# A change to a kernel

A Trainium2 kernel in raw Bass for eight cores. Each change is traced through the code before it is run; then its result is given, and at the end why.

## The inputs

From the reference program:

~~~python
kernel_name = 'mk_recurrent_d1_jaxref_1024_0486b5'
def setup_inputs(seed: int = 0):
    np.random.seed(seed)
    _w = jnp.asarray
    def _L0_attn_setup():
        import jax, jax.numpy as jnp
        import numpy as np
        NUM_HEADS = 16
        USE_MASKING = True
        NEG_INF = -1000000000.0
        key = jax.random.key(seed)
        k1, k2 = jax.random.split(key)
        B, S, D = (2, 2048, 1024)
        x = jax.random.normal(k1, (B, S, D), dtype=jnp.float32)
        qkv_weights = jax.random.normal(k2, (D, 3 * D), dtype=jnp.float32) * (1.0 / np.sqrt(D))
        return {'x': x, 'qkv_weights': qkv_weights}
    _L0_attn_in = _L0_attn_setup()
    def _L0_ffn_setup():
        import jax, jax.numpy as jnp
        import numpy as np
        B, S, IN, OUT = (4, 8192, 1024, 1024)
        EPS = 1e-06
        def _xla_quantized_matmul(x2d, weight_q, weight_scale):
            amax = jnp.max(jnp.abs(x2d), axis=-1, keepdims=True)
            x_scale = jnp.maximum(amax, EPS) / 127.0
            x_q = jnp.clip(jnp.round(x2d / x_scale), -128, 127).astype(jnp.int8)
            acc = jax.lax.dot_general(x_q, weight_q, (((1,), (1,)), ((), ())), preferred_element_type=jnp.int32)
            return acc.astype(jnp.float32) * x_scale * weight_scale[None, :]
        key = jax.random.key(seed)
        k1, k2, k3, k4 = jax.random.split(key, 4)
        x = jax.random.normal(k1, (B, S, IN), dtype=jnp.float32)
        weight_q = jax.random.randint(k2, (OUT, IN), -128, 128, dtype=jnp.int32).astype(jnp.int8)
        weight_scale = jax.random.uniform(k3, (OUT,), dtype=jnp.float32, minval=0.001, maxval=0.01)
        bias = jax.random.normal(k4, (OUT,), dtype=jnp.float32) * 0.01
        return {'x': x, 'weight_q': weight_q, 'weight_scale': weight_scale, 'bias': bias}
    _L0_ffn_in = _L0_ffn_setup()
    _d = {
        "L0_attn_x": _L0_attn_in["x"],
        "L0_attn_qkv_weights": _L0_attn_in["qkv_weights"],
        "L0_ffn_weight_q": _L0_ffn_in["weight_q"],
        "L0_ffn_weight_scale": _L0_ffn_in["weight_scale"],
        "L0_ffn_bias": _L0_ffn_in["bias"],
    }
    _x0 = _d["L0_attn_x"]
    _d["L0_attn_x"] = jax.random.normal(jax.random.fold_in(jax.random.key(seed), 1), (4, 4096, 1024), dtype=_x0.dtype)
    del _x0
    return _d
~~~

## The kernel

This version passes the check below.

~~~python
import numpy as np
import ml_dtypes
import concourse.bass as bass
import concourse.mybir as mybir
from contextlib import ExitStack
from concourse.bass_utils import run_bass_kernel_spmd
F32 = mybir.dt.float32
BF16 = mybir.dt.bfloat16
I8 = mybir.dt.int8
AF = mybir.ActivationFunctionType
ALU = mybir.AluOpType
AX = mybir.AxisListType
D = 1024
DL = 512
NPAIR = 4
TC = 512
EPS_LN = 1e-5
EPS_Q = 1e-6
INV127 = 1.0 / 127.0
MAGIC = 12582912.0
NE = 7
VLAG = 4
LAG, HOLD = 3, 2
class Plan:
    def __init__(self, NT, NC):
        self.NT, self.NC = NT, NC
        self.seq = []
        CH = list(range(NC - 1, -1, -1))
        self.units = [(c, P, jb) for c in CH for P in range(NPAIR) for jb in range(4 * c + 4)]
        self.group = {(c, P): n for n, (c, P) in enumerate((c, P) for c in CH for P in range(NPAIR))}
        self.first_part()
        self.second_part()
        self.place = {}
        count = {}
        for e in self.seq:
            kind = e[0]
            if kind in ("q", "f") and e[-1] < 7:
                continue
            key = e[:-1] if kind in ("q", "f") else e
            for name in (kind,) + (("bank",) if kind in ("q", "f", "xt") else ()):
                self.place[name, key] = count.get(name, 0)
                count[name] = count.get(name, 0) + 1
        self.ngroup = len(self.group)
    def at(self, *key):
        return self.place[key[0], key]
    def bank(self, *key):
        return self.place["bank", key]
    def first_part(self):
        NT, add = self.NT, self.seq.append
        early = {NT - 8: ("pl", NT - 4), NT - 6: ("pn", NT - 4), NT - 5: ("pm", NT - 4),
                 NT - 4: ("pq", NT - 4), NT - 7: ("pl", NT - 3), NT - 3: ("pn", NT - 3),
                 NT - 2: ("pm", NT - 3)}
        self.early = set(early.values())
        for e in (("load", 0), ("load", 1), ("wk",), ("load", 2), ("load", 3), ("stats", 0),
                  ("stats", 1), ("cast",), ("norm", 0), ("norm", 1), ("wv",), ("stats", 2), ("tr", 0)):
            add(e)
        for i in range(NT):
            if i == 6:
                add(("wq",))
            if i == 10:
                add(("cst",))
            if i + 1 < NT:
                add(("tr", i + 1))
            add(("kk", i))
            if i + 2 < NT:
                add(("norm", i + 2))
            if i >= VLAG:
                add(("vv", i - VLAG))
            if i + 4 < NT:
                add(("load", i + 4))
            if i >= 1:
                add(("scat", i - 1))
            if i + 3 < NT:
                add(("stats", i + 3))
            if i in early:
                add(early[i])
            if i == NT - 2:
                for k in range(8):
                    add(("q", self.NC - 1, 0, k))
        add(("scat", NT - 1))
        for i in range(NT - VLAG, NT - 2):
            add(("vv", i))
    def steps(self):
        NT, NC, units = self.NT, self.NC, self.units
        at_unit = {x: n for n, x in enumerate(units)}
        order = []
        for c in range(NC - 1, -1, -1):
            qs = [("q", c, f) for f in range(1, 4)] + [None] if c == NC - 1 else \
                 [("q", c, f) for f in range(4)]
            for j in range(4):
                order.append(("xt", 4 * c + j))
                if qs[j]:
                    order.append(qs[j])
                order.append(("f", 4 * c + j))
        steps = []
        for s in order:
            if s[0] == "xt":
                at, i = len(steps), s[1]
                steps.append({"e": s, "w": 2.0, "side": [], "by": len(units)})
                for ahead, kind in ((24, "pl"), (18, "pn"), (14, "pm"), (8, "pq")):
                    if (kind, i) not in self.early and not (i == NT - 4):
                        steps[max(0, at - ahead)]["side"].append((kind, i))
                continue
            if s[0] == "q":
                by = at_unit[s[1], s[2], 0] - 2
            else:
                by = at_unit[s[1] // 4, 0, 4 * (s[1] // 4) + 3] - 5
            steps += [{"e": s + (k,), "w": 1.0, "side": [], "by": by} for k in range(8)]
        for n in range(len(steps) - 2, -1, -1):
            steps[n]["by"] = min(steps[n]["by"], steps[n + 1]["by"])
        return steps
    def second_part(self):
        NU, units, seq = len(self.units), self.units, self.seq
        steps = self.steps()
        have = {e[:-1] for e in seq if e[0] == "q"}
        gated = set()
        later = []
        room = []
        for c, P, jb in units:
            jj = jb - 4 * c
            room.append((1.0, 0.5, 0.0, 0.0)[jj] if jj > 0 else 1.0)
        now = {"u": 0, "n": 0}
        def due(upto):
            for item in [it for it in later if it[0] <= upto]:
                later.remove(item)
                kind, i = item[1]
                seq.append(item[1])
                if kind == "th":
                    later.append((now["u"] + 2, ("gm", i)))
                else:
                    gated.add(i)
        def step():
            s = steps[now["n"]]
            now["n"] += 1
            seq.extend(s["side"])
            e = s["e"]
            if e[0] == "f" and e[-1] == 7:
                while later:
                    due(later[0][0])
            seq.append(e)
            if e[0] == "q" and e[-1] == 7:
                have.add(e[:-1])
            if e[0] == "f" and e[-1] == 7:
                later.append((now["u"] + 4, ("th", e[1])))
        def pace(u):
            most, w, r, v = 0.0, 0.0, 0.0, u
            for s in steps[now["n"]:]:
                while v < s["by"] and v < NU:
                    r += room[v]
                    v += 1
                w += s["w"]
                most = max(most, w / max(r, 0.5))
            return most
        def av(u):
            c, P, jb = units[u]
            seq.append(("av", u))
            if jb == 4 * c + 3:
                n = self.group[c, P]
                seq.append(("norm_o", n))
                while any(4 * c + j not in gated for j in range(4)):
                    if later:
                        due(later[0][0])
                    else:
                        step()
                seq.append(("out", n))
        pend = []
        for _ in range(9):
            step()
        credit = 0.0
        for u, (c, P, jb) in enumerate(units):
            now["u"] = u
            while ("q", c, P) not in have:
                step()
            if jb == min(2, 4 * c + 1):
                seq.append(("res", self.group[c, P]))
            seq.append(("sc", u))
            pend.append(u)
            if u < 2:
                seq.append(("vv", self.NT - 2 + u))
            due(u)
            if not (units[pend[0]][2] == 0 and len(pend) <= LAG + HOLD):
                for _ in range(2):
                    if len(pend) > LAG:
                        av(pend.pop(0))
            credit += room[u] * pace(u)
            while now["n"] < len(steps) and credit >= steps[now["n"]]["w"]:
                credit -= steps[now["n"]]["w"]
                step()
        while pend:
            av(pend.pop(0))
def build_program(S=4096):
    NT = S // 128
    NC = S // TC
    G = S // 64
    plan = Plan(NT, NC)
    units = plan.units
    NG = plan.ngroup
    chunk_pair = {n: cp for cp, n in plan.group.items()}
    nc = bass.Bass("TRN2", target_bir_lowering=False)
    x_h = nc.dram_tensor("x", [S, D], F32, kind="ExternalInput").ap()
    xr_h = nc.dram_tensor("xr", [S, DL], F32, kind="ExternalInput").ap()
    wq_h = nc.dram_tensor("wq", [D, DL], F32, kind="ExternalInput").ap()
    wk_h = nc.dram_tensor("wk", [D, DL], F32, kind="ExternalInput").ap()
    wv_h = nc.dram_tensor("wv", [D, DL], F32, kind="ExternalInput").ap()
    w8_h = nc.dram_tensor("w8", [D, DL], I8, kind="ExternalInput").ap()
    wsc_h = nc.dram_tensor("wsc", [DL], F32, kind="ExternalInput").ap()
    bia_h = nc.dram_tensor("bia", [DL], F32, kind="ExternalInput").ap()
    idb_h = nc.dram_tensor("idb", [128, 128], BF16, kind="ExternalInput").ap()
    out_h = nc.dram_tensor("out", [S, DL], F32, kind="ExternalOutput").ap()
    stack = ExitStack()
    def sb(name, shape, dt, st=stack):
        return st.enter_context(nc.sbuf_tensor(name, shape, dt))
    def ps(name, shape, dt):
        return stack.enter_context(nc.psum_tensor(name, shape, dt))
    def sem(name):
        return stack.enter_context(nc.semaphore(name))
    kT = sb("kT", [128, NPAIR, S], BF16)
    v_aug = sb("v_aug", [128, NT, 8, 65], BF16)
    xnT = sb("xnT", [128, NC, 8, TC], BF16)
    Wq = sb("Wq", [128, 8, DL], BF16)
    w8s = sb("w8s", [128, 8, DL], BF16)
    idb = sb("idb_s", [128, 128], BF16)
    nhalf = sb("nhalf", [128, 1], F32)
    mv = sb("mv", [128, NT, 2], F32)
    bnst = sb("bnst", [128, 2, 12], F32)
    vpe = sb("vpe", [128, 2], F32)
    rstd = sb("rstd", [128, NT], F32)
    nmr = sb("nmr", [128, NT], F32)
    amx = sb("amx", [128, NT], F32)
    qinv = sb("qinv", [128, NT], F32)
    xsc = sb("xsc", [128, NT], F32)
    linv = sb("linv", [128, 2, 4], F32)
    wscB = sb("wscB", [128, DL], F32)
    biaB = sb("biaB", [128, DL], F32)
    qlast = sb("qlast", [128, NPAIR, TC], BF16)
    x2 = [sb(f"x2_{i}", [128, D], F32) for i in range(2)]
    xqb = sb("xqb", [128, D], BF16)
    xqT = [sb(f"xqT{i}", [128, 8, 128], BF16) for i in range(2)]
    first = ExitStack()
    Wk = sb("Wk", [128, 8, DL], BF16, first)
    Wv = sb("Wv", [128, 8, DL], BF16, first)
    Wkv = Wk[:].rearrange("p k (q h d) -> p k q h d", q=NPAIR, h=2)
    xst = [sb(f"xst{i}", [128, D], F32, first) for i in range(4)]
    xnb = [sb(f"xnb{i}", [128, D], BF16, first) for i in range(2)]
    first.close()
    wkst = [w[:].rearrange("p k f -> p (k f)").bitcast(F32).rearrange("p (k f) -> p k f", f=DL)
            for w in (Wq, w8s)]
    eT = [sb(f"eT{i}", [128, 1024], BF16) for i in range(NE)]
    glast = sb("glast", [128, 4, DL], BF16)
    qT = [xnT[:, c + 1, 0:4, :] for c in range(NC - 1)] + [qlast[:]]
    gB = [xnT[:, c + 1, 4:8, :] for c in range(NC - 1)] + [glast[:]]
    z1 = sb("z1", [128, DL], F32)
    th = sb("th", [128, DL], F32)
    on = sb("on", [128, 4, 128], F32)
    xres = [sb(f"xres{i}", [128, 4, 128], F32) for i in range(2)]
    outs = [sb(f"outs{i}", [128, 4, 128], F32) for i in range(2)]
    sT = [ps(f"sT{i}", [128, 1024], F32) for i in range(2)]
    O = ps("O", [128, 1024], F32)
    pm = [ps(f"pm{i}", [128, 512], F32) for i in range(2)]
    Ov = O[:].rearrange("p (h x) -> p h x", h=2)[:, :, 0:260].rearrange(
        "p h (t e) -> p h t e", e=65)
    s_wk = [sem(f"wk_in{j}") for j in range(4)]
    s_wv, s_wq, s_w8 = (sem(n) for n in ("wv_in", "wq_in", "w8_in"))
    s_wkc = [sem("act_wk"), sem("pool_wk")]
    s_cst, s_id = sem("const_in"), sem("ident_in")
    s_x = [sem(f"x_in{i}") for i in range(4)]
    s_x2 = [sem(f"x2_in{i}") for i in range(2)]
    s_xr = [sem(f"xr_in{i}") for i in range(2)]
    s_st = [sem(f"out_at{i}") for i in range(2)]
    s_half, s_ones = sem("pool_nhalf"), sem("dve_ones")
    s_bn, s_agg = sem("dve_bnstats"), sem("dve_aggr")
    s_vpe, s_rst, s_nmr = sem("pool_vpe"), sem("pool_rstd"), sem("pool_nmr")
    s_xn, s_tr, s_xT = sem("act_xn"), sem("pe_tr"), sem("dve_xnT")
    s_k, s_v, s_vev = sem("pe_k"), sem("pe_v"), sem("act_v")
    s_sca = sem("dve_scatter")
    s_pn, s_pmx, s_pq1, s_pq = sem("pool_xn"), sem("dve_max"), sem("dve_quant1"), sem("dve_quant")
    s_bank, s_free = sem("pe_bank"), sem("dve_bank")
    s_z, s_th, s_gate = sem("pool_z"), sem("act_tanh"), sem("dve_gate")
    s_sc, s_exp, s_msk, s_av = sem("pe_scores"), sem("act_exp"), sem("pool_mask"), sem("pe_av")
    s_li, s_O, s_on, s_res = sem("dve_linv"), sem("dve_O"), sem("dve_on"), sem("pool_out")
    def weights(dst, src):
        return dict(out=dst[:], in_=src.rearrange("(kk p) f -> p kk f", p=128))
    def rows(h, c, P):
        return h[TC * c:TC * c + TC, 128 * P:128 * P + 128].rearrange("(t p) d -> p t d", p=128)
    def diagonal(u):
        c, P, jb = units[u]
        return jb - 4 * c
    masked = {}
    for u in range(len(units)):
        if diagonal(u) >= 0:
            masked[u] = len(masked)
    def staged(j):
        return wkst[j // 2][:, 2 * (j % 2):2 * (j % 2) + 2, :]
    def sync_program(s):
        for e in plan.seq:
            if e[0] == "wk":
                for j in range(4):
                    s.dma_start(out=staged(j), in_=wk_h[256 * j:256 * j + 256, :].rearrange(
                        "(kk p) f -> p kk f", p=128)).then_inc(s_wk[j], 16)
            elif e[0] == "load":
                i = e[1]
                if i >= 4:
                    s.wait_ge(s_xn, i - 3)
                    s.wait_ge(s_agg, i - 3)
                s.dma_start(out=xst[i % 4][:], in_=x_h[128 * i:128 * i + 128, :]).then_inc(s_x[i % 4], 16)
            elif e[0] == "pl":
                i, n = e[1], plan.at(*e)
                if n >= 2:
                    s.wait_ge(s_pq, n - 1)
                s.dma_start(out=x2[n % 2][:], in_=x_h[128 * i:128 * i + 128, :]).then_inc(s_x2[n % 2], 16)
            elif e[0] == "res":
                n = e[1]
                if n == 0:
                    s.wait_ge(s_sca, NT)
                if n >= 2:
                    s.wait_ge(s_res, n - 1)
                s.dma_start(out=xres[n % 2][:], in_=rows(xr_h, *chunk_pair[n])).then_inc(s_xr[n % 2], 16)
            elif e[0] == "out":
                n = e[1]
                s.wait_ge(s_res, n + 1)
                s.dma_start(out=rows(out_h, *chunk_pair[n]), in_=outs[n % 2][:]).then_inc(s_st[n % 2], 16)
        s.wait_ge(s_st[0], 16 * (NG // 2))
        s.wait_ge(s_st[1], 16 * (NG // 2))
    def pool_program(g):
        g.memset(nhalf[:], -0.5).then_inc(s_half, 1)
        for e in plan.seq:
            if e[0] == "cast":
                for j in (1, 3):
                    g.wait_ge(s_wk[j], 16)
                    g.tensor_copy(Wk[:, 2 * j:2 * j + 2, :], staged(j)).then_inc(s_wkc[1], 1)
            elif e[0] == "wv":
                g.dma_start(**weights(Wv, wv_h)).then_inc(s_wv, 16)
            elif e[0] == "wq":
                for h in (0, 1):
                    g.wait_ge(s_wkc[h], 2)
                g.dma_start(**weights(Wq, wq_h)).then_inc(s_wq, 16)
                g.dma_start(**weights(w8s, w8_h)).then_inc(s_w8, 16)
            elif e[0] == "stats":
                i = e[1]
                b = i % 2
                g.wait_ge(s_agg, i + 1)
                g.tensor_scalar_add(vpe[:, b:b + 1], mv[:, i, 1:2], EPS_LN).then_inc(s_vpe, 1)
                if i == 0:
                    g.wait_ge(s_half, 1)
                g.wait_ge(s_vpe, i + 1)
                g.tensor_tensor(rstd[:, i:i + 1], vpe[:, b:b + 1], nhalf[:], ALU.pow).then_inc(s_rst, 1)
                g.wait_ge(s_rst, i + 1)
                g.tensor_scalar(nmr[:, i:i + 1], mv[:, i, 0:1], rstd[:, i:i + 1], -1.0,
                                ALU.mult, ALU.mult).then_inc(s_nmr, 1)
            elif e[0] == "pn":
                i, n = e[1], plan.at(*e)
                g.wait_ge(s_x2[n % 2], 16 * (n // 2 + 1))
                g.wait_ge(s_nmr, i + 1)
                g.tensor_scalar(x2[n % 2][:], x2[n % 2][:], rstd[:, i:i + 1], nmr[:, i:i + 1],
                                ALU.mult, ALU.add).then_inc(s_pn, 1)
            elif e[0] == "f" and e[2] == 7:
                n = plan.at("f", e[1])
                g.wait_ge(s_free, plan.bank("f", e[1]) + 1)
                g.tensor_tensor(z1[:], z1[:], biaB[:], ALU.add).then_inc(s_z, 1)
            elif e[0] == "sc" and e[1] in masked:
                u = e[1]
                o = 128 * diagonal(u)
                dg = eT[u % NE][:].rearrange("p (b n) -> p b n", b=2)[:, :, o:o + 128]
                g.wait_ge(s_exp, u + 1)
                g.affine_select(dg, dg, [[0, 2], [1, 128]], ALU.is_ge, 0.0, base=0,
                                channel_multiplier=-1).then_inc(s_msk, 1)
            elif e[0] == "out":
                n = e[1]
                b = n % 2
                g.wait_ge(s_on, n + 1)
                g.wait_ge(s_xr[b], 16 * (n // 2 + 1))
                if n >= 2:
                    g.wait_ge(s_st[b], 16 * (n // 2))
                g.tensor_tensor(outs[b][:], on[:], xres[b][:], ALU.add).then_inc(s_res, 1)
    def vector_program(v):
        v.memset(v_aug[:, :, :, 64:65], 2.0).then_inc(s_ones, 1)
        for e in plan.seq:
            if e[0] == "stats":
                i = e[1]
                b = i % 2
                v.wait_ge(s_x[i % 4], 16 * (i // 4 + 1))
                for h in (0, 1):
                    v.bn_stats(bnst[:, b, 6 * h:6 * h + 6],
                               xst[i % 4][:, 512 * h:512 * h + 512]).then_inc(s_bn, 1)
                v.wait_ge(s_bn, 2 * i + 2)
                v.bn_aggr(mv[:, i, :], bnst[:, b, :]).then_inc(s_agg, 1)
            elif e[0] == "tr":
                i = e[1]
                c, j = i // 4, i % 4
                v.wait_ge(s_tr, i + 1)
                v.tensor_copy(xnT[:, c, :, 128 * j:128 * j + 128],
                              pm[i % 2][:].bitcast(BF16).rearrange("p (k f) -> p k f", k=8)
                              ).then_inc(s_xT, 1)
            elif e[0] == "scat":
                i = e[1]
                kd = kT[:, :, :].rearrange("p q (d m) -> p q d m", m=G)
                v.wait_ge(s_k, i + 1)
                v.tensor_copy(kd[:, :, :, 2 * i:2 * i + 2], sT[i % 2][:, 0:512].rearrange(
                    "p (m q d) -> p q d m", m=2, q=NPAIR)).then_inc(s_sca, 1)
            elif e[0] == "pm":
                i, n = e[1], plan.at(*e)
                col = slice(i, i + 1)
                v.wait_ge(s_pn, n + 1)
                v.reduce_max(amx[:, col], x2[n % 2][:], AX.X, apply_absolute_value=True).then_inc(s_pmx, 1)
                v.wait_ge(s_pmx, 4 * n + 1)
                v.tensor_scalar_max(amx[:, col], amx[:, col], EPS_Q).then_inc(s_pmx, 1)
                v.wait_ge(s_pmx, 4 * n + 2)
                v.tensor_scalar_mul(xsc[:, col], amx[:, col], INV127)
                v.reciprocal(qinv[:, col], amx[:, col]).then_inc(s_pmx, 1)
                v.wait_ge(s_pmx, 4 * n + 3)
                v.tensor_scalar_mul(qinv[:, col], qinv[:, col], 127.0).then_inc(s_pmx, 1)
            elif e[0] == "pq":
                i, n = e[1], plan.at(*e)
                v.wait_ge(s_pmx, 4 * n + 4)
                v.tensor_scalar(x2[n % 2][:], x2[n % 2][:], qinv[:, i:i + 1], MAGIC,
                                ALU.mult, ALU.add).then_inc(s_pq1, 1)
                v.wait_ge(s_pq1, n + 1)
                if n >= 1:
                    v.wait_ge(s_bank, plan.bank("xt", prepared[n - 1]) + 1)
                v.tensor_scalar_sub(xqb[:], x2[n % 2][:], MAGIC).then_inc(s_pq, 1)
            elif e[0] == "xt":
                i, n, b = e[1], plan.at(*e), plan.bank(*e)
                v.wait_ge(s_bank, b + 1)
                v.tensor_copy(xqT[n % 2][:], pm[b % 2][:].bitcast(BF16).rearrange(
                    "p (k f) -> p k f", k=8)).then_inc(s_free, 1)
            elif e[0] == "q" and e[3] == 7:
                c, f, b = e[1], e[2], plan.bank(*e[:3])
                v.wait_ge(s_bank, b + 1)
                v.tensor_scalar_mul(qT[c][:, f, :], pm[b % 2][:], 0.125).then_inc(s_free, 1)
            elif e[0] == "f" and e[2] == 7:
                i, n, b = e[1], plan.at(*e[:2]), plan.bank(*e[:2])
                v.wait_ge(s_bank, b + 1)
                if n == 0:
                    v.wait_ge(s_vev, NT)
                    v.wait_ge(s_cst, 32)
                else:
                    v.wait_ge(s_gate, n)
                v.scalar_tensor_tensor(z1[:], pm[b % 2][:], xsc[:, i:i + 1], wscB[:],
                                       ALU.mult, ALU.mult).then_inc(s_free, 1)
            elif e[0] == "gm":
                i, n = e[1], plan.at(*e)
                v.wait_ge(s_th, n + 1)
                v.scalar_tensor_tensor(gB[i // 4][:, i % 4, :], th[:], 1.0, z1[:],
                                       ALU.add, ALU.mult).then_inc(s_gate, 1)
            elif e[0] == "norm_o":
                n = e[1]
                c, P = chunk_pair[n]
                v.wait_ge(s_av, ends[n] + 1)
                v.reciprocal(linv[:], Ov[:, :, :, 64]).then_inc(s_li, 1)
                v.wait_ge(s_li, n + 1)
                if n >= 1:
                    v.wait_ge(s_res, n)
                v.tensor_tensor(on[:].rearrange("p t (h e) -> p h t e", h=2), Ov[:, :, :, 0:64],
                                linv[:].unsqueeze(3).to_broadcast([128, 2, 4, 64]),
                                ALU.mult).then_inc(s_O, 1)
            elif e[0] == "out":
                n = e[1]
                c, P = chunk_pair[n]
                v.wait_ge(s_O, n + 1)
                v.wait_ge(s_gate, plan.at("gm", 4 * c + 3) + 1)
                v.tensor_tensor(on[:], on[:], gB[c][:, :, 128 * P:128 * P + 128],
                                ALU.mult).then_inc(s_on, 1)
    def scalar_program(a):
        a.dma_start(out=idb[:], in_=idb_h).then_inc(s_id, 16)
        for e in plan.seq:
            if e[0] == "cast":
                for j in (0, 2):
                    a.wait_ge(s_wk[j], 16)
                    a.activation(Wk[:, 2 * j:2 * j + 2, :], staged(j), AF.Copy).then_inc(s_wkc[0], 1)
            elif e[0] == "cst":
                a.dma_start(out=wscB[:], in_=wsc_h.partition_broadcast(128)).then_inc(s_cst, 16)
                a.dma_start(out=biaB[:], in_=bia_h.partition_broadcast(128)).then_inc(s_cst, 16)
            elif e[0] == "norm":
                i = e[1]
                if i >= 2:
                    a.wait_ge(s_tr, i - 1)
                a.wait_ge(s_nmr, i + 1)
                a.activation(xnb[i % 2][:], xst[i % 4][:], AF.Identity, bias=nmr[:, i:i + 1],
                             scale=rstd[:, i:i + 1]).then_inc(s_xn, 1)
            elif e[0] == "vv":
                i = e[1]
                a.wait_ge(s_v, i + 1)
                a.activation(v_aug[:, i, :, 0:64], O[:, 512 * (i % 2):512 * (i % 2) + 512].rearrange(
                    "p (h e) -> p h e", h=8), AF.Copy).then_inc(s_vev, 1)
            elif e[0] == "th":
                n = plan.at(*e)
                a.wait_ge(s_z, n + 1)
                a.activation(th[:], z1[:], AF.Tanh, scale=0.5).then_inc(s_th, 1)
            elif e[0] == "sc":
                u = e[1]
                o = 128 * max(0, diagonal(u))
                a.wait_ge(s_sc, u + 1)
                a.activation(eT[u % NE][:].rearrange("p (b n) -> p b n", b=2)[:, :, o:512],
                             sT[u % 2][:].rearrange("p (b n) -> p b n", b=2)[:, :, o:512],
                             AF.Exp).then_inc(s_exp, 1)
    def tensor_program(t):
        def bank_free(b):
            if b >= 2:
                t.wait_ge(s_free, b - 1)
            else:
                t.wait_ge(s_xT, NT - 1 + b)
        exps = 0
        for e in plan.seq:
            if e[0] == "tr":
                i = e[1]
                pv = pm[i % 2][:].bitcast(BF16)
                if i == 0:
                    t.wait_ge(s_id, 16)
                if i >= 2:
                    t.wait_ge(s_xT, i - 1)
                t.wait_ge(s_xn, i + 1)
                for k in range(8):
                    ins = t.transpose(pv[:, 128 * k:128 * k + 128],
                                      xnb[i % 2][:, 128 * k:128 * k + 128], idb[:])
                ins.then_inc(s_tr, 1)
            elif e[0] == "kk":
                i = e[1]
                c, j = i // 4, i % 4
                if i == 0:
                    for h in (0, 1):
                        t.wait_ge(s_wkc[h], 2)
                if i >= 2:
                    t.wait_ge(s_sca, i - 1)
                t.wait_ge(s_xT, i + 1)
                for m in (0, 1):
                    for k in range(8):
                        for h in (0, 1):
                            ins = t.matmul(
                                sT[i % 2][64 * h:64 * h + 64, 256 * m:256 * m + 256],
                                xnT[:, c, k, 128 * j + 64 * m:128 * j + 64 * m + 64],
                                Wkv[:, k, :, h, :], start=(k == 0), stop=(k == 7))
                ins.then_inc(s_k, 1)
            elif e[0] == "vv":
                i = e[1]
                c, j = i // 4, i % 4
                vp = O[:, 512 * (i % 2):512 * (i % 2) + 512]
                if i == 0:
                    t.wait_ge(s_wv, 16)
                if i >= 2:
                    t.wait_ge(s_vev, i - 1)
                for k in range(8):
                    ins = t.matmul(vp, xnT[:, c, k, 128 * j:128 * j + 128], Wv[:, k, :],
                                   start=(k == 0), stop=(k == 7))
                ins.then_inc(s_v, 1)
            elif e[0] == "xt":
                n, b = plan.at(*e), plan.bank(*e)
                pv = pm[b % 2][:].bitcast(BF16)
                bank_free(b)
                t.wait_ge(s_pq, n + 1)
                for k in range(8):
                    ins = t.transpose(pv[:, 128 * k:128 * k + 128],
                                      xqb[:, 128 * k:128 * k + 128], idb[:])
                ins.then_inc(s_bank, 1)
            elif e[0] == "q":
                c, f, k = e[1:]
                b = plan.bank("q", c, f)
                if k == 0:
                    bank_free(b)
                    if b == 0:
                        t.wait_ge(s_wq, 16)
                        t.wait_ge(s_xT, NT)
                ins = t.matmul(pm[b % 2][:], Wq[:, k, 128 * f:128 * f + 128], xnT[:, c, k, :],
                               start=(k == 0), stop=(k == 7))
                if k == 7:
                    ins.then_inc(s_bank, 1)
            elif e[0] == "f":
                i, k = e[1:]
                b, n = plan.bank("f", i), plan.at("f", i)
                if k == 0:
                    if n == 0:
                        t.wait_ge(s_w8, 16)
                    t.wait_ge(s_free, max(b - 1, plan.bank("xt", i) + 1))
                ins = t.matmul(pm[b % 2][:], xqT[plan.at("xt", i) % 2][:, k, :], w8s[:, k, :],
                               start=(k == 0), stop=(k == 7))
                if k == 7:
                    ins.then_inc(s_bank, 1)
            elif e[0] == "sc":
                u = e[1]
                c, P, jb = units[u]
                o = 128 * max(0, diagonal(u))
                if u == 0:
                    t.wait_ge(s_sca, NT)
                if u >= 2 and u - 1 > exps:
                    t.wait_ge(s_exp, u - 1)
                    exps = u - 1
                if jb == 0:
                    t.wait_ge(s_free, plan.bank("q", c, P) + 1)
                for h in (0, 1):
                    ins = t.matmul(sT[u % 2][:, 512 * h + o:512 * h + 512],
                                   kT[64 * h:64 * h + 64, P, 128 * jb:128 * jb + 128],
                                   qT[c][64 * h:64 * h + 64, P, o:512], start=True, stop=True)
                ins.then_inc(s_sc, 1)
            elif e[0] == "av":
                u = e[1]
                c, P, jb = units[u]
                if u in masked:
                    t.wait_ge(s_msk, masked[u] + 1)
                elif u + 1 > exps:
                    t.wait_ge(s_exp, u + 1)
                    exps = u + 1
                if u == 0:
                    t.wait_ge(s_vev, NT)
                    t.wait_ge(s_ones, 1)
                elif jb == 0:
                    t.wait_ge(s_O, plan.group[c, P])
                for h in (0, 1):
                    for it in range(max(0, diagonal(u)), 4):
                        ins = t.matmul(
                            O[:, 512 * h + 65 * it:512 * h + 65 * it + 65],
                            eT[u % NE][:, 512 * h + 128 * it:512 * h + 128 * it + 128],
                            v_aug[:, jb, 2 * P + h, :],
                            start=(jb == 0 and it == 0), stop=(jb == 4 * c + it),
                            skip_group_check=True)
                ins.then_inc(s_av, 1)
    prepared = [e[1] for e in plan.seq if e[0] == "pq"]
    ends = [max(u for u, (c, P, jb) in enumerate(units) if (c, P) == chunk_pair[n]) for n in range(NG)]
    with nc.Block() as block:
        @block.sync
        def _(s):
            sync_program(s)
        @block.gpsimd
        def _(g):
            pool_program(g)
        @block.vector
        def _(v):
            vector_program(v)
        @block.scalar
        def _(s):
            scalar_program(s)
        @block.tensor
        def _(t):
            tensor_program(t)
    stack.close()
    return nc
_NC_CACHE = {}
def _get_nc(S):
    if S not in _NC_CACHE:
        _NC_CACHE[S] = build_program(S)
    return _NC_CACHE[S]
def kernel(L0_attn_x, L0_attn_qkv_weights, L0_ffn_weight_q, L0_ffn_weight_scale,
           L0_ffn_bias):
    x = np.asarray(L0_attn_x)
    W = np.asarray(L0_attn_qkv_weights)
    w8 = np.asarray(L0_ffn_weight_q)
    wsc = np.asarray(L0_ffn_weight_scale)
    bia = np.asarray(L0_ffn_bias)
    B, S, D_ = x.shape
    assert D_ == D
    ident_b = np.eye(128, dtype=ml_dtypes.bfloat16)
    nc = _get_nc(S)
    in_maps = []
    for c in range(8):
        b, half = c // 2, c % 2
        hs = DL * half
        in_maps.append({
            "x": np.ascontiguousarray(x[b]),
            "xr": np.ascontiguousarray(x[b][:, hs:hs + DL]),
            "wq": np.ascontiguousarray(W[:, hs:hs + DL]),
            "wk": np.ascontiguousarray(W[:, D + hs:D + hs + DL]),
            "wv": np.ascontiguousarray(W[:, 2 * D + hs:2 * D + hs + DL]),
            "w8": np.ascontiguousarray(w8[hs:hs + DL, :].T),
            "wsc": np.ascontiguousarray(wsc[hs:hs + DL]),
            "bia": np.ascontiguousarray(bia[hs:hs + DL]),
            "idb": ident_b,
        })
    res = run_bass_kernel_spmd(nc, in_maps, core_ids=list(range(8)))
    out = np.empty((B, S, D), dtype=np.float32)
    for c in range(8):
        b, half = c // 2, c % 2
        out[b][:, DL * half:DL * half + DL] = np.asarray(res.results[c]["out"])
    return out
~~~

## The check

Each version is built for the chip and then run in the instruction-level simulator with its race detector on. The run must end, and the outputs must be finite and agree with the reference within bounds. A version can fail by a data race, a semaphore race, a deadlock, NaN or inf, wrong values, a read of memory that it has not written, or a refusal by the build. The simulator fills memory that was never written with NaN and refuses most reads of bytes that still belong to an earlier tile.

## Change 1, to the kernel above

~~~diff
--- before.py
+++ after.py
@@ -21,6 +21,7 @@
 NE = 7
 VLAG = 4
 LAG, HOLD = 3, 2
+NL = NPAIR
 class Plan:
     def __init__(self, NT, NC):
         self.NT, self.NC = NT, NC
@@ -151,10 +152,14 @@
                 w += s["w"]
                 most = max(most, w / max(r, 0.5))
             return most
+        last = len(self.group) - 1
         def av(u):
             c, P, jb = units[u]
             seq.append(("av", u))
-            if jb == 4 * c + 3:
+            if (c, P) == (0, NPAIR - 1) and jb >= 2:
+                seq.append(("norm_o", last, jb - 2))
+                seq.append(("out", last, jb - 2))
+            elif jb == 4 * c + 3:
                 n = self.group[c, P]
                 seq.append(("norm_o", n))
                 while any(4 * c + j not in gated for j in range(4)):
@@ -171,14 +176,16 @@
             now["u"] = u
             while ("q", c, P) not in have:
                 step()
-            if jb == min(2, 4 * c + 1):
+            if (c, P, jb) == (0, 0, 0):
+                seq.append(("resl",))
+            if c > 0 and jb == 2:
                 seq.append(("res", self.group[c, P]))
             seq.append(("sc", u))
             pend.append(u)
             if u < 2:
                 seq.append(("vv", self.NT - 2 + u))
             due(u)
-            if not (units[pend[0]][2] == 0 and len(pend) <= LAG + HOLD):
+            if c == 0 or not (units[pend[0]][2] == 0 and len(pend) <= LAG + HOLD):
                 for _ in range(2):
                     if len(pend) > LAG:
                         av(pend.pop(0))
@@ -256,9 +263,13 @@
     outs = [sb(f"outs{i}", [128, 4, 128], F32) for i in range(2)]
     sT = [ps(f"sT{i}", [128, 1024], F32) for i in range(2)]
     O = ps("O", [128, 1024], F32)
-    pm = [ps(f"pm{i}", [128, 512], F32) for i in range(2)]
-    Ov = O[:].rearrange("p (h x) -> p h x", h=2)[:, :, 0:260].rearrange(
-        "p h (t e) -> p h t e", e=65)
+    pmb = ps("pm", [128, 1024], F32)
+    pm = [pmb[:, 512 * i:512 * i + 512] for i in range(2)]
+    Ob = [O, pmb]
+    Ov = [w[:].rearrange("p (h x) -> p h x", h=2)[:, :, 0:260].rearrange(
+        "p h (t e) -> p h t e", e=65) for w in Ob]
+    resl = [x2[j // 2][:, 512 * (j % 2):512 * (j % 2) + 512].rearrange("p (t d) -> p t d", t=4)
+            for j in range(NL)]
     s_wk = [sem(f"wk_in{j}") for j in range(4)]
     s_wv, s_wq, s_w8 = (sem(n) for n in ("wv_in", "wq_in", "w8_in"))
     s_wkc = [sem("act_wk"), sem("pool_wk")]
@@ -266,7 +277,9 @@
     s_x = [sem(f"x_in{i}") for i in range(4)]
     s_x2 = [sem(f"x2_in{i}") for i in range(2)]
     s_xr = [sem(f"xr_in{i}") for i in range(2)]
+    s_xl = [sem(f"xl_in{j}") for j in range(NL)]
     s_st = [sem(f"out_at{i}") for i in range(2)]
+    s_sl = sem("out_last_at")
     s_half, s_ones = sem("pool_nhalf"), sem("dve_ones")
     s_bn, s_agg = sem("dve_bnstats"), sem("dve_aggr")
     s_vpe, s_rst, s_nmr = sem("pool_vpe"), sem("pool_rstd"), sem("pool_nmr")
@@ -282,6 +295,10 @@
         return dict(out=dst[:], in_=src.rearrange("(kk p) f -> p kk f", p=128))
     def rows(h, c, P):
         return h[TC * c:TC * c + TC, 128 * P:128 * P + 128].rearrange("(t p) d -> p t d", p=128)
+    def home(n):
+        return (n - (NG - NL)) % 2 if n >= NG - NL else 0
+    def tiles(e):
+        return slice(0, 4) if len(e) == 2 else (slice(0, 3), slice(3, 4))[e[2]]
     def diagonal(u):
         c, P, jb = units[u]
         return jb - 4 * c
@@ -315,12 +332,21 @@
                 if n >= 2:
                     s.wait_ge(s_res, n - 1)
                 s.dma_start(out=xres[n % 2][:], in_=rows(xr_h, *chunk_pair[n])).then_inc(s_xr[n % 2], 16)
+            elif e[0] == "resl":
+                s.wait_ge(s_pq, NT)
+                for j in range(NL):
+                    s.dma_start(out=resl[j], in_=rows(xr_h, *chunk_pair[NG - NL + j])).then_inc(s_xl[j], 16)
             elif e[0] == "out":
-                n = e[1]
-                s.wait_ge(s_res, n + 1)
-                s.dma_start(out=rows(out_h, *chunk_pair[n]), in_=outs[n % 2][:]).then_inc(s_st[n % 2], 16)
-        s.wait_ge(s_st[0], 16 * (NG // 2))
-        s.wait_ge(s_st[1], 16 * (NG // 2))
+                n, ts, j = e[1], tiles(e), e[1] - (NG - NL)
+                s.wait_ge(s_res, plan.at(*e) + 1)
+                if j >= 0:
+                    s.dma_start(out=rows(out_h, *chunk_pair[n])[:, ts, :], in_=resl[j][:, ts, :]
+                                ).then_inc(s_sl, 16)
+                else:
+                    s.dma_start(out=rows(out_h, *chunk_pair[n]), in_=outs[n % 2][:]).then_inc(s_st[n % 2], 16)
+        s.wait_ge(s_st[0], 16 * ((NG - NL) // 2))
+        s.wait_ge(s_st[1], 16 * ((NG - NL) // 2))
+        s.wait_ge(s_sl, 16 * (NL + 1))
     def pool_program(g):
         g.memset(nhalf[:], -0.5).then_inc(s_half, 1)
         for e in plan.seq:
@@ -364,7 +390,7 @@
                 g.wait_ge(s_exp, u + 1)
                 g.affine_select(dg, dg, [[0, 2], [1, 128]], ALU.is_ge, 0.0, base=0,
                                 channel_multiplier=-1).then_inc(s_msk, 1)
-            elif e[0] == "out":
+            elif e[0] == "out" and e[1] < NG - NL:
                 n = e[1]
                 b = n % 2
                 g.wait_ge(s_on, n + 1)
@@ -443,23 +469,30 @@
                 v.scalar_tensor_tensor(gB[i // 4][:, i % 4, :], th[:], 1.0, z1[:],
                                        ALU.add, ALU.mult).then_inc(s_gate, 1)
             elif e[0] == "norm_o":
-                n = e[1]
+                n, m, ts = e[1], plan.at(*e), tiles(e)
+                w = ts.stop - ts.start
                 c, P = chunk_pair[n]
-                v.wait_ge(s_av, ends[n] + 1)
-                v.reciprocal(linv[:], Ov[:, :, :, 64]).then_inc(s_li, 1)
-                v.wait_ge(s_li, n + 1)
-                if n >= 1:
-                    v.wait_ge(s_res, n)
-                v.tensor_tensor(on[:].rearrange("p t (h e) -> p h t e", h=2), Ov[:, :, :, 0:64],
-                                linv[:].unsqueeze(3).to_broadcast([128, 2, 4, 64]),
+                v.wait_ge(s_av, (ends[n] if len(e) == 2 else ends[n] - 1 + e[2]) + 1)
+                v.reciprocal(linv[:, :, ts], Ov[home(n)][:, :, ts, 64]).then_inc(s_li, 1)
+                v.wait_ge(s_li, m + 1)
+                if m >= 1:
+                    v.wait_ge(s_res, m)
+                v.tensor_tensor(on[:, ts, :].rearrange("p t (h e) -> p h t e", h=2),
+                                Ov[home(n)][:, :, ts, 0:64],
+                                linv[:, :, ts].unsqueeze(3).to_broadcast([128, 2, w, 64]),
                                 ALU.mult).then_inc(s_O, 1)
             elif e[0] == "out":
-                n = e[1]
+                n, m, ts, j = e[1], plan.at(*e), tiles(e), e[1] - (NG - NL)
                 c, P = chunk_pair[n]
-                v.wait_ge(s_O, n + 1)
+                v.wait_ge(s_O, m + 1)
                 v.wait_ge(s_gate, plan.at("gm", 4 * c + 3) + 1)
-                v.tensor_tensor(on[:], on[:], gB[c][:, :, 128 * P:128 * P + 128],
+                v.tensor_tensor(on[:, ts, :], on[:, ts, :], gB[c][:, ts, 128 * P:128 * P + 128],
                                 ALU.mult).then_inc(s_on, 1)
+                if j >= 0:
+                    v.wait_ge(s_on, m + 1)
+                    v.wait_ge(s_xl[j], 16)
+                    v.tensor_tensor(resl[j][:, ts, :], on[:, ts, :], resl[j][:, ts, :],
+                                    ALU.add).then_inc(s_res, 1)
     def scalar_program(a):
         a.dma_start(out=idb[:], in_=idb_h).then_inc(s_id, 16)
         for e in plan.seq:
@@ -602,16 +635,22 @@
                     t.wait_ge(s_vev, NT)
                     t.wait_ge(s_ones, 1)
                 elif jb == 0:
-                    t.wait_ge(s_O, plan.group[c, P])
+                    n = plan.group[c, P]
+                    if n == NG - NL + 1:
+                        t.wait_ge(s_free, nbank)
+                    else:
+                        t.wait_ge(s_O, n if n <= NG - NL else n - 1)
+                av_at = Ob[home(plan.group[c, P])]
                 for h in (0, 1):
                     for it in range(max(0, diagonal(u)), 4):
                         ins = t.matmul(
-                            O[:, 512 * h + 65 * it:512 * h + 65 * it + 65],
+                            av_at[:, 512 * h + 65 * it:512 * h + 65 * it + 65],
                             eT[u % NE][:, 512 * h + 128 * it:512 * h + 128 * it + 128],
                             v_aug[:, jb, 2 * P + h, :],
                             start=(jb == 0 and it == 0), stop=(jb == 4 * c + it),
                             skip_group_check=True)
                 ins.then_inc(s_av, 1)
+    nbank = sum(1 for k in plan.place if k[0] == "bank")
     prepared = [e[1] for e in plan.seq if e[0] == "pq"]
     ends = [max(u for u, (c, P, jb) in enumerate(units) if (c, P) == chunk_pair[n]) for n in range(NG)]
     with nc.Block() as block:
~~~

### Trace

1. The hunks, in order.
- `NL = NPAIR` = 4.
- `av`: the last group (c 0, P 3) emits split `norm_o`/`out` after jb 2 and jb 3.
- `resl` event at unit (0,0,0); `res` kept for c > 0; hold skipped for c == 0.
- `pmb` [128,1024] F32 replaces two `pm` tiles. `Ob`, a list `Ov`, and `resl` views of `x2`.
- Semaphores `s_xl[4]`, `s_sl`; helpers `home`, `tiles`.
- Sync: residual loads, stores from `resl`, new final counts.
- Pool: `out` only for groups below 28.
- Vector: sliced `norm_o`/`out`, with the residual add for the last four groups.
- Tensor: `av_at`, a changed wait at jb 0, `nbank`.

2. Sizes. NT = 32, NC = 8, NG = 32. Groups 28..31 are chunk 0, and `home` gives 0, 1, 0, 1. PSUM holds `sT` 4 banks, `O` 2 and `pmb` 2, which makes 8. Each `pm[i]` slice is 512 fp32, one whole bank. Each head of `Ob[1]` takes columns 0..259 of its own bank. Space is unchanged.

3. Can `s.wait_ge(s_pq, NT)` in `resl` starve a later `pl` on the sync queue? The chunk 0 steps inherit a deadline from the last `f`: `at_unit[0,0,3] - 5` = NU-18. The rooms of chunk 1 P 3 are 1,1,1,1,1,0.5,0,0 for NU-24..NU-17. At u = NU-19 the remaining room is 0.5, so credit grows by 0.5·w/0.5 = w and every remaining step is issued. Thus all `pl`, `pn`, `pm` and `pq` events precede `resl` at NU-16, and 32 `pq` increments arrive. No cycle here. Since the last access to `x2` is the second `pq` instruction, which increments `s_pq`, the residual loads do not overwrite live data either.

4. Can group 29 take the `pm` banks too soon? Its first `av` has `t.wait_ge(s_free, nbank)`. `nbank` counts every `xt`, `q` and `f` placement, and Vector increments `s_free` once for each. All of those steps are before this `av` in the sequence, so the count is reachable and every bank has been read out. Group 28 waits `s_O` 28 (groups 0..27 normalised). Group 30 waits 29, so group 28 has left `O`. Group 31 waits 30, so group 29 has left `pmb`. The reuse between whole groups is ordered.

5. `s_res` now has two incrementers: Pool for 28 outs, Vector for the rest. Could a Vector increment satisfy a wait meant for Pool? The first Vector increment follows `norm_o` with m = 28, which waits `s_res` 28, so all Pool increments have landed. Indices run on: (31,0) is 31 and (31,1) is 32. Sync waits for 32 and 33, both produced by Vector. This is sound.

6. DMA counts. `s_xr` and `s_st` serve 14 groups per slot, and the final wait is 16·14. `s_sl` gets stores for 28, 29, 30, (31,0), (31,1), five in all, against `16 * (NL + 1)` = 80; only the full total is waited on. Each `s_xl[j]` has one load. The store of `resl[3][:, 0:3]` and the later add into `resl[3][:, 3]` touch disjoint bytes.

7. Vector chain. `reciprocal` then `wait_ge(s_li, m + 1)`, multiply then `s_O` m+1, gate then `s_on` m+1, add. Shapes for the split are [128,2,3,64] and [128,2,1,64]. The residual add has two SBUF inputs starting at partition 0, and each multiply has at most one PSUM input. Legal. `linv` and `on` are reused only after the previous `out` has passed `s_O` and `s_on`.

8. The earlier release in chunk 0 shortens `pend`. `eT[u % 7]` needs `av(u-7)` issued before `sc(u)`; a shorter `pend` only helps. At the end three units remain and are popped back to back: av(NU-3), av(NU-2), av(NU-1).

9. Now the split group, home 1. Unit NU-2 is jb 2, and unit NU-1 is jb 3. At (31,0) Vector waits `s_av` ≥ ends[31] - 1 + 0 + 1 = NU-1, which av(NU-2) supplies. It then reads `Ov[1][:, :, 0:3, 64]` and `Ov[1][:, :, 0:3, 0:64]`, columns 0..194 of both `pmb` banks over 128 partitions. The data are final: tile it ends at jb == it.

10. What does PE do meanwhile? av(NU-1) has jb 3, so neither `u == 0` nor `elif jb == 0` applies; its only wait is `t.wait_ge(s_msk, masked[u] + 1)`. It writes `av_at[:, 512*h + 195 : 512*h + 260]`, the same two banks and all four quadrants. Does the mask wait order it after the Vector reads? Pool's mask waits only `s_exp`, and the exponential waits only `s_sc`; neither depends on the (31,0) reads. In the other direction Vector waits for av(NU-2), not av(NU-1). So a PE write and Vector reads of one bank × quadrant have no order.

11. Are disjoint columns enough? The Trainium skill's PSUM page says a TensorE write and a VectorE read on one bank and quadrant collide even at different addresses, raise `PSUM_COLLISION`, and must be guarded by bank. Before the change, `norm_o` waited for all of a group's `av` units, and the next group waited for `s_O`, so no such overlap was allowed. In this version the wait by group no longer covers the inside of group 31.

12. Weighing. The loads, counts and bank takeover close by steps 3 to 6. What remains is the unordered access to the `pmb` banks by `norm_o` (31,0) and av(NU-1). The bytes are disjoint, so values would agree unless the conflict itself is checked; a byte-only detector would let it through. The forecast is a PSUM bank conflict reported as a data race.

Verdict before the run: it fails with a data race (chance of passing: 24 in 100).

### Result

The version failed with a data race.

~~~text
PsumBankConflict: PSUM bank conflict (core 0): DVE READ(pm) and the earlier PE WRITE(pm) both use PSUM bank 6, partitions 0-31, and nothing orders them: the earlier instruction is PE instruction #7679 and engine DVE is only synchronized with PE instructions through #7678.
Prior Instruction I-12485 :  PE Matmult out=[dt.float32@pm_set+195:[[1024, 128], [1, 65]]] in=[dt.bfloat16@v_aug_set+1950:[[16640, 128], [1, 65]], dt.bfloat16@eT1_set+384:[[1024, 128], [1, 128]]] start_tensor_calc=False stop_tensor_calc=True tile_size=(128, 128) tile_position=(0, 0) 
Current Instruction I-2344 : DVE Reciprocal out=[dt.float32@linv_set:[[8, 128], [4, 2], [1, 3]]] in=[dt.float32@pm_set+64:[[1024, 128], [512, 2], [65, 3]]]  update:S[dve_linv]++1
~~~

## Trying a fix

Step 10 found it: PE #7679, writing pm+195 in bank 6, is av(NU-1)'s first matmul; the DVE Reciprocal over three tiles is (31,0), ordered only through #7678, av(NU-2)'s last. PE needs a wait for `norm_o` (31,0), whose multiply is the last read.

~~~diff
--- before.py
+++ after.py
@@ -641,4 +641,6 @@
                     else:
                         t.wait_ge(s_O, n if n <= NG - NL else n - 1)
+                if u == len(units) - 1:
+                    t.wait_ge(s_O, plan.at("norm_o", NG - 1, 0) + 1)
                 av_at = Ob[home(plan.group[c, P])]
                 for h in (0, 1):
~~~

The new wait is `s_O` >= 32. The (31,0) multiply supplies it after the reciprocal, so both reads precede the last matmuls; (31,1) still waits for `s_av` NU. Vector needs only av(NU-2), earlier outs and residual loads for that count, so no cycle forms. No memory or semaphore is added. The remaining risk is a second fault in the `x2` reuse or the split stores, and the counts there agree. Chance of passing: 92 in 100.

The patched version passed the check.

The run confirms that the `s_O` wait orders both (31,0) reads before the last unit's matmuls; the patched version was not run on a chip. It cures the fault. It gives up the overlap of the jb 3 matmuls with those two reads, which share their banks, but the split stays: the gate multiply, residual add and first store may still run beside them. The code shows no other place to mend.

## Why change 1 failed

The deciding rule is from the PSUM page of the Trainium skill, and the check enforces it: a TensorE write and a VectorE read must be ordered per bank and quadrant, whatever columns they use. In the passing kernel `norm_o` waited for the whole group's `av`, and the next group's jb 0 waited for `s_O`.

The skill page measured this pair on a chip: `PSUM_COLLISION`, status 1004, wrong read data. An overlap in time there would do harm; this kernel was not run on a chip.

The trace in hindsight. Step 10 decided it and holds, and step 11 supplied the rule. Step 7 gives the reuse loosely: `linv` is guarded by Vector's `s_O` wait (below group 28 Vector never waits for `s_on`), and `on`, which the residual add still reads after `s_on`, by the `s_res` wait in `norm_o`. Recounted: there are 576 units, so the last is u = 575, and 575 mod 7 = 1 gives `eT1`; the (31,0) wait for a count of 575 is met by u = 574. Step 12 left open whether the checker looks at banks or only at bytes; the result settles that it looks at banks. Its words that values would agree because the bytes are disjoint hold for the simulator only: on a chip, reads that collide mostly return wrong data. The closures in steps 3 to 6 were not contradicted, and the patched version, which keeps those lines, passed in the simulator.

To carry over. When the readout of an accumulator group is split so that part is read before its last matmul, compare the remaining matmuls with the read by PSUM bank and quadrant, not by column, and look for a wait between them.
